# A change to a kernel

A Trainium2 kernel in raw Bass. Each change is traced through the code before it is run; then its result is given, and at the end why.

## The inputs

From the reference program:

~~~python
kernel_name = 'mk_seq_preln_d2_jaxref_r8_1abd85'
~~~

The reference program's inputs, by name, type and shape:

~~~text
L0_attn_z: float32 [2, 1024, 128]
L0_attn_wq: float32 [128, 64]
L0_attn_wk: float32 [128, 64]
L0_attn_wv: float32 [128, 64]
L0_attn_fcq_w: float32 [64, 1024]
L0_attn_fcq_b: float32 [1024]
L0_attn_fck_w: float32 [64, 1024]
L0_attn_fck_b: float32 [1024]
L0_attn_fcv_w: float32 [64, 1024]
L0_attn_fcv_b: float32 [1024]
L0_attn_fco_w: float32 [1024, 128]
L0_attn_fco_b: float32 [128]
L0_ffn_router_w: float32 [8, 128]
L0_ffn_up_proj: float32 [8, 128, 256]
L0_ffn_down_proj: float32 [8, 128, 128]
L1_attn_W_kv_down: float32 [128, 128]
L1_attn_W_k_up: float32 [128, 128]
L1_attn_W_v_up: float32 [128, 128]
L1_attn_W_q: float32 [128, 128]
L1_attn_W_q_rope: float32 [128, 32]
L1_attn_W_k_rope: float32 [128, 32]
L1_attn_W_o: float32 [128, 128]
L1_ffn_Wr1: float32 [128, 32]
L1_ffn_br1: float32 [32]
L1_ffn_Wr2: float32 [32, 8]
L1_ffn_br2: float32 [8]
L1_ffn_Ws1: float32 [128, 512]
L1_ffn_bs1: float32 [512]
L1_ffn_Ws2: float32 [512, 128]
L1_ffn_bs2: float32 [128]
L1_ffn_We1: float32 [8, 128, 512]
L1_ffn_be1: float32 [8, 512]
L1_ffn_We2: float32 [8, 512, 128]
L1_ffn_be2: float32 [8, 128]
~~~

## The kernel

This version passes the check below. Parts that the changes do not touch are left out, as marked.

~~~python
import numpy as np
from contextlib import ExitStack
import concourse.bass as bass
from concourse import mybir
F32 = mybir.dt.float32
F32R = mybir.dt.float32r
U32 = mybir.dt.uint32
ACT = mybir.ActivationFunctionType
ALU = mybir.AluOpType
AX = mybir.AxisListType
ds, ts = bass.ds, bass.ts
P = 128
E = 128
B, T = 2, 1024
N = B * T
NT = N // P
TT = T // P
BLK = 512
# ... lines 19 to 36 left out
        ins = nc.vector.bn_stats(m.stats[:, t, :], m.x[:, t, :])
# ... lines 38 to 40 left out
        ins = nc.vector.bn_aggr(m.mv[:, t, :], m.stats[:, t, :])
# ... lines 42 to 53 left out
        ins = nc.vector.tensor_scalar(m.xn[:, j % 2, t, :], m.x[:, at, :], m.mv[:, at, 0:1], m.rstd[:, at:at + 1],
                                      ALU.subtract, ALU.mult)
# ... lines 56 to 61 left out
        ins = nc.tensor.transpose(tr[j % 2][:, ts(t, P)], m.xn[:, j % 2, t, :], m.ident[:, :])
# ... lines 63 to 69 left out
def l0_prologue(nc, m, d):
    with ExitStack() as ctx:
        def sb(name, shape, dt=F32):
            return ctx.enter_context(nc.sbuf_tensor(name, shape, dt))
        def pb(name, shape):
            return ctx.enter_context(nc.psum_tensor(name, shape, F32))
# ... lines 76 to 96 left out
        def sem(name):
            return m.ctx.enter_context(nc.semaphore(name))
# ... lines 99 to 262 left out
def step_script(n):
    has = step_units(n + 1 < STEPS0, n > 0)
    out = []
    for kt in range(TT):
        for at, part in enumerate((("ST", kt, 0), ("ST", kt, 1), ("PV", kt - 1, 0), ("PV", kt - 1, 1))):
            if part[0] == "ST" or kt or n:
                out.append(part)
            out += [("UNIT",) + u for u in GAPS.get((kt, at), []) if u in has]
# ... lines 271 to 283 left out
def l0_attention(nc, m, d):
    with ExitStack() as ctx:
        def sb(name, shape, dt=F32):
            return ctx.enter_context(nc.sbuf_tensor(name, shape, dt))
        def sem(name):
            return m.ctx.enter_context(nc.semaphore(name))
        R2 = range(2)
        qq = [[sb(f"qq{a}{h}", [P, T], F32R) for h in R2] for a in R2]
        q2 = [[sb(f"q2_{a}{h}", [P, T], F32R) for h in R2] for a in R2]
        prob = [sb(f"prob{s}", [P, 2, T]) for s in range(4)]
        psum_k = [sb(f"psum_k{a}", [P, 2, T]) for a in R2]
# ... lines 295 to 305 left out
        st = [ctx.enter_context(nc.psum_tensor(f"st{h}", [P, BLK], F32)) for h in R2]
        pv = ctx.enter_context(nc.psum_tensor("pv", [P, T], F32))
        work = [ctx.enter_context(nc.psum_tensor(f"work{h}", [P, 2, BLK], F32)) for h in R2]
# ... lines 309 to 312 left out
        st_filled, exp_done, pv_done, ut_ready = sem("st_filled"), sem("exp_done"), sem("pv_done"), sem("ut_ready")
# ... lines 314 to 318 left out
        def _(sp):
# ... lines 320 to 324 left out
            def rows(k, u):
                sp.wait_ge(read, u + 1)
                for h in R2:
# ... lines 328 to 332 left out
            def sums(k, u):
# ... lines 334 to 340 left out
                for hh in R2:
# ... lines 342 to 358 left out
        def _(pool):
            for a in R2:
                for h in R2:
# ... lines 362 to 369 left out
            for n in range(STEPS0):
                total = psum_k[n % 2]
                for kt in range(1, TT):
                    for h in R2:
                        pool.wait_ge(exp_done, 4 * TT * n + 4 * kt + 2 + h + 1)
                        if kt == 1:
                            if h == 0 and n >= 2:
                                pool.wait_ge(filled, place(n - 1, ("l", 0)) + 1)
                            nc.gpsimd.tensor_tensor(total[:, h, :], prob[0][:, h, :], prob[1][:, h, :],
                                                    ALU.add).then_inc(summed, 1)
                        else:
                            pool.wait_ge(summed, per * n + 2 * (kt - 2) + h + 1)
                            nc.gpsimd.tensor_tensor(total[:, h, :], total[:, h, :], prob[kt % 4][:, h, :],
                                                    ALU.add).then_inc(summed, 1)
        @block.scalar
        def _(act):
            def project(k, j, u):
                act.wait_ge(filled, u + 1)
                for h in R2:
# ... lines 389 to 396 left out
            for u, (kind, x) in enumerate(in_psum(FIRST_UNITS)):
                if kind == "q":
                    project(0, x, u)
            for n in range(STEPS0):
                for what, *rest in step_script(n):
# ... lines 402 to 404 left out
                    elif what == "PV":
# ... lines 406 to 408 left out
                    else:
                        kt, j = rest
                        for h in R2:
# ... lines 412 to 415 left out
                            elif n:
                                act.wait_ge(pv_done, 2 * TT * (n - 1) + 2 * (kt + 4) + j + 1)
                                act.wait_ge(summed, 14 * (n - 1) + 2 * (kt + 3) + h + 1)
                            nc.scalar.activation(prob[kt % 4][:, h, ts(j, BLK)], st[h][:, :], ACT.Exp,
                                                 scale=D0 ** -0.5).then_inc(exp_done, 1)
            for j in R2:
                keep_product(STEPS0 - 1, j)
        @block.vector
        def _(v):
            def unit(kind, x, u, k):
                buf = work[u % 2]
                if kind == "q":
                    cols = ts(x, BLK)
                    for h in R2:
                        head = 2 * (k % PAIRS) + h
                        v.wait_ge(hi_done, 4 * k + 2 * x + h + 1)
                        ins = nc.vector.scalar_tensor_tensor(q2[k % 2][h][D0:P, cols], buf[D0:P, h, :],
# ... lines 433 to 435 left out
                elif kind == "s":
                    v.wait_ge(filled, u + 1)
                    nc.vector.reduce_max(mx[:, x % 2, :, x // 2], buf[:, :, :], AX.X).then_inc(read, 1)
# ... lines 439 to 442 left out
                elif kind == "m":
                    v.wait_ge(row_loaded, 80 * k + 16)
                    v.wait_ge(filled, u + 1)
                    nc.vector.scalar_tensor_tensor(mrow[:, :], buf[0:2 * TT, 0, 0:P], -1.0, tcol[:, :],
                                                   ALU.mult, ALU.subtract).then_inc(read, 1)
                elif kind == "l":
                    v.wait_ge(filled, u + 1)
                    nc.vector.tensor_copy(rsum[:, :], buf[:, 0, :]).then_inc(read, 1)
                elif kind == "r":
                    v.wait_ge(sums_moved, 64 * k + 16)
                    nc.vector.reciprocal(inv_c[:, :], sums_c[:, :]).then_inc(inv_ready, 1)
                elif kind == "n":
# ... lines 455 to 457 left out
                else:
                    v.wait_ge(filled, u + 1)
                    out = m.out_t[:, ds(batch(k), T)]
                    nc.vector.tensor_tensor(out, buf[:, :, :].rearrange("p a n -> p (a n)"), out, ALU.add
                                            ).then_inc(read, 1)
            def run(units, base, done, ahead):
                seen = 0
                for kind, x in units:
                    unit(kind, x, base + seen, done if kind in "lrng" else ahead)
# ... lines 467 to 473 left out
        def _(pe):
            def unit(kind, x, u, k):
                buf = work[u % 2]
                if u >= 2:
                    pe.wait_ge(read, u - 1)
                if kind == "q":
                    cols = ds(batch(k) + BLK * x, BLK)
                    for h in R2:
                        head = 2 * (k % PAIRS) + h
                        for part in R2:
                            ins = nc.tensor.matmul(buf[:, h, :],
                                                   m.w_all[:, head, part, :, :].rearrange("p a c -> p (a c)"),
                                                   m.aq[:, cols], start=(part == 0), stop=(part == 1))
                elif kind == "s":
# ... lines 488 to 491 left out
                    nc.tensor.matmul(buf[:, 0, :], qq[k % 2][0][0:D0, ts(t, P)], m.ak[0:D0, keys],
                                     start=True, stop=True)
                    ins = nc.tensor.matmul(buf[:, 1, :], qq[k % 2][1][D0:P, ts(t, P)], m.kb[D0:P, keys],
                                           start=True, stop=True)
                elif kind == "m":
                    pe.wait_ge(mmax_ready, k + 1)
                    ins = nc.tensor.matmul(buf[0:2 * TT, 0, 0:P], mmax[:, :, :].rearrange("p h t -> p (h t)"),
                                           m.ident[:, :], start=True, stop=True)
                elif kind == "l":
                    pe.wait_ge(summed, 14 * (k + 1))
                    for q in range(4):
                        ins = nc.tensor.matmul(buf[32 * q:32 * (q + 1), 0, :], ones[:, :],
                                               psum_k[k % 2][:, q // 2, ts(q % 2, BLK)], start=True, stop=True)
                else:
                    pe.wait_ge(norm_done, k + 1)
                    for j in R2:
                        ins = nc.tensor.matmul(buf[:, j, :], m.g_all[:, k % PAIRS, :], on[:, ts(j, BLK)],
                                               start=True, stop=True)
                ins.then_inc(filled, 1)
            def product(s, kt, j):
                pe.wait_ge(exp_done, 4 * TT * s + 4 * kt + 2 * j + 2)
                if kt == 0 and s:
                    pe.wait_ge(ut_ready, 2 * (s - 1) + j + 1)
                for h in R2:
                    ins = nc.tensor.matmul(pv[D0 * h:D0 * (h + 1), ts(j, BLK)], m.c_all[:, TT * (s // PAIRS) + kt, :],
                                           prob[kt % 4][:, h, ts(j, BLK)],
# ... lines 518 to 520 left out
            for u, (kind, x) in enumerate(in_psum(FIRST_UNITS)):
                unit(kind, x, u, 0)
            for n in range(STEPS0):
                for what, *rest in step_script(n):
# ... lines 525 to 528 left out
                    elif what == "PV":
                        kt, j = rest
                        product(n if kt >= 0 else n - 1, kt % TT, j)
                    else:
# ... lines 533 to 536 left out
                        for h in R2:
                            at = 4 * TT * n + 4 * kt + 2 * j + h
                            if at >= 2:
                                pe.wait_ge(exp_done, at - 1)
# ... lines 541 to 544 left out
            for j in R2:
# ... lines 546 to 549 left out
def residual_out(nc, m, d):
    with ExitStack() as ctx:
        ob = ctx.enter_context(nc.sbuf_tensor("ob", [P, BLK], F32))
        tr = ctx.enter_context(nc.psum_tensor("trr", [P, TPB, P], F32))
        def sem(name):
            return m.ctx.enter_context(nc.semaphore(name))
# ... lines 556 to 587 left out
def split_chunks(m):
    width = 9 * P
    out = []
    for arrays in m.split:
        flat = [a[:, :, :].rearrange("p u d -> p (u d)") for a in arrays]
        size = flat[0].shape[1]
        for at in range(0, size, width):
            out.append([a[:, at:min(at + width, size)] for a in flat])
# ... lines 596 to 600 left out
def router(nc, m, d, layer, w_dram, w1_dram, b1_dram, b2_dram):
    L = str(layer)
    with ExitStack() as ctx:
        def sb(name, shape, dt=F32):
            return ctx.enter_context(nc.sbuf_tensor(name + "_r" + L, shape, dt))
        def sem(name):
            return m.ctx.enter_context(nc.semaphore(name + "_r" + L))
# ... lines 608 to 627 left out
        step, shifted, exp_done, gate_ready = sem("step"), sem("shifted"), sem("exp_done"), sem("gate_ready")
        x_split, w_lead, experts_loaded = sem("x_split"), sem("w_lead"), sem("experts_loaded")
        sources = m.split
        m.split = [(sb(f"whole{n}", lead.shape), lead, rest) for n, (_, lead, rest) in enumerate(sources)]
# ... lines 632 to 637 left out
        def _(sp):
# ... lines 639 to 643 left out
            for (whole, _, _), (src, _, _) in zip(m.split, sources):
# ... lines 645 to 663 left out
        def _(v):
# ... lines 665 to 688 left out
            v.wait_ge(exp_done, 1)
# ... lines 690 to 705 left out
            else:
                nc.vector.tensor_tensor(col[:, 3, :], top[:, :, 1], top[:, :, 0], ALU.subtract).then_inc(shifted, 1)
                v.wait_ge(exp_done, 2)
# ... lines 709 to 724 left out
        def _(act):
# ... lines 726 to 741 left out
            nc.scalar.activation(ex[:, :, :], lg[:, :, :], ACT.Exp).then_inc(exp_done, 1)
            if layer == 1:
                act.wait_ge(shifted, 2)
                nc.scalar.activation(col[:, 7, :], col[:, 3, :], ACT.Exp, scale=1.0 / TOPK).then_inc(exp_done, 1)
# ... lines 746 to 769 left out
def experts0(nc, m, d):
    with ExitStack() as ctx:
        def sb(name, shape, dt=F32):
            return ctx.enter_context(nc.sbuf_tensor(name, shape, dt))
        def pb(name, shape):
            return ctx.enter_context(nc.psum_tensor(name, shape, F32))
        def sem(name):
            return m.ctx.enter_context(nc.semaphore(name))
# ... lines 778 to 863 left out
def l1_prologue(nc, m, d):
    with ExitStack() as ctx:
        def sb(name, shape, dt=F32):
            return ctx.enter_context(nc.sbuf_tensor(name, shape, dt))
        def pb(name, shape):
            return ctx.enter_context(nc.psum_tensor(name, shape, F32))
        def sem(name):
            return m.ctx.enter_context(nc.semaphore(name))
# ... lines 872 to 945 left out
                nc.scalar.copy(m.xt_all[:, ts(j, BLK)], tr[j % 2][:, :]).then_inc(xt_ready, 1)
            copy_xt(0)
            act.wait_ge(loaded, 16 * 8)
            for j in range(NBLK):
                if j + 1 < NBLK:
                    copy_xt(j + 1)
                act.wait_ge(ck_filled, j + 1)
                nc.scalar.copy(m.ck_all[:, ts(j, BLK)], ckp[:, :]).then_inc(ck_ready, 1)
                for u in (2 * j, 2 * j + 1):
                    act.wait_ge(rot_step, u + 1)
                    if u >= 2:
                        act.wait_ge(packed, u - 1)
                    c = 2 + 2 * rotary[u % 2][2]
                    nc.scalar.activation(low[u % 2][:, :], rot[u % 2][:, :], ACT.Copy, scale=m.coef[:, c:c + 1])
                    nc.scalar.copy(hi[u % 2][:, :], rot[u % 2][:, :]).then_inc(hi_ready, 1)
        @block.tensor
        def _(pe):
            transpose_block(nc, pe, m, 0, tr, xn_ready, xt_ready, transposed)
            pe.wait_ge(loaded, 16 * 8)
            for j in range(NBLK):
                if j + 1 < NBLK:
                    transpose_block(nc, pe, m, j + 1, tr, xn_ready, xt_ready, transposed)
                pe.wait_ge(xt_ready, j + 1)
                if j:
                    pe.wait_ge(ck_ready, j)
                nc.tensor.matmul(ckp[:, :], wkv[:, :], m.xt_all[:, ts(j, BLK)], start=True, stop=True
                                 ).then_inc(ck_filled, 1)
                for u in (2 * j, 2 * j + 1):
                    if u % 2:
                        pe.wait_ge(ck_ready, j + 1)
                        if j:
                            pe.wait_ge(v_read, j)
                        for t in range(TPB):
                            ins = nc.tensor.matmul(vp[:, t, :], m.ck_all[:, ts(TPB * j + t, P)], wv[:, :],
                                                   start=True, stop=True)
                        ins.then_inc(v_filled, 1)
                    if u >= 2:
                        pe.wait_ge(r_read, u - 1)
                    src, _, n = rotary[u % 2]
                    for s in range(2):
                        ins = nc.tensor.matmul(rp[u % 2][s][:, :], wrope[:, 2 * n + s, :], src[:, ts(j, BLK)],
                                               start=True, stop=True)
                    ins.then_inc(r_filled, 1)
def q_pieces(kt):
    lo = P * kt
    return [(lo, BLK), (BLK, T)] if lo < BLK else [(lo, T)]
def s_width(t):
    return (t + 1) * P
def streams1():
    scores = [("ST", n, kt, g) for n in range(STEPS1) for kt in range(TT) for g in range(4)]
    values = [("PV", n, kt, x) for n in range(STEPS1) for kt in range(TT) for x in range(len(q_pieces(kt)))]
    maxima = []
    for k in range(STEPS1):
        maxima += [("e", k, t, x) for t in range(TPB) for x in range(2)]
        for x in range(2):
            maxima += [("s", k, t, 2 * x + h) for h in range(2) for t in range(TPB, TT)] + [("m", k, x)]
    projections = [(kind, k, j) for k in range(STEPS1) for j in range(2) for kind in "kq"]
    return [scores, values, maxima, projections, [("t", k) for k in range(STEPS1)]]
def pass_time(width):
    return max(0.2, 0.24 * width / BLK)
def pe_time(item):
    kind = item[0]
    if kind == "ST":
        return sum(pass_time(hi - lo) for lo, hi in q_pieces(item[2]))
    if kind == "PV":
        lo, hi = q_pieces(item[2])[item[3]]
        return 0.15 + 0.95 * (hi - lo) / BLK
    if kind == "e":
        return 2 * pass_time(s_width(item[2]))
    if kind == "s":
        return pass_time(BLK) + pass_time(s_width(item[2]) - BLK)
    return {"k": 1.0, "q": 1.0, "m": 0.2, "t": 0.9}[kind]
def read_time(item):
    kind = item[0]
    if kind == "ST":
        return 0.17 + 0.85 * (T - P * item[2]) / T
    if kind in "es":
        return (2 if kind == "e" else 1) * (0.16 + s_width(item[2]) / 960)
    return {"k": 1.4, "q": 1.4, "m": 0.3, "t": 0.8, "PV": 0.0}[kind]
def banks_of(item):
# ... lines 1026 to 1031 stand in the diff
def plan1():
    queues = [list(s) for s in streams1()]
    order, place, before = [], {}, {}
    free, holder = [0.0] * BANKS, [None] * BANKS
    done, clock = {}, {"PE": 0.0, "ACT": 0.0, "DVE": 0.0, "POOL": 0.0}
    def ready(item):
        kind, n = item[0], item[1]
        if kind == "ST":
            back = TT * n + item[2] - 2
            need = [("row", n, item[3] // 2)]
            need += [("PV", back // TT, back % TT, len(q_pieces(back % TT)) - 1)] * (back >= 0)
        elif kind == "PV":
            need = [("masked", n, item[2])] + [("ut", n - 1)] * (n > 0)
        elif kind in "es":
            half = int(kind == "s")
            need = [("loaded", 4 * n + 2 * half + 1)] + [("freed", n - 2, half)] * (n >= 2)
        elif kind == "m":
            need = [("s", n, TT - 1, 2 * item[2] + h) for h in range(2)]
        elif kind == "t":
            need = [("ut", n)]
        else:
            at = 4 * n + 2 * item[2] + (kind == "q")
            need = [("ST", n - 2, 0, 3)] * (n >= 2) + [("head", at - 2)] * (at >= 2)
        return max([done[x] + TURN for x in need], default=0.0) if all(x in done for x in need) else None
    def choose(item):
        want = banks_of(item)
        sets = [(b,) for b in range(BANKS)] if want == 1 else [(b, b + 1) for b in range(0, BANKS, 2)] if want else [()]
        return min(sets, key=lambda s: (max([free[b] for b in s], default=0.0), -free[s[0] ^ 1] if want == 1 else 0))
    while any(queues):
        found = []
        for q in queues:
            at = ready(q[0]) if q else None
            if at is not None:
                banks = choose(q[0])
# ... lines 1066 to 1073 stand in the diff
        order.append(item)
        place[item] = banks[0] if banks else None
        before[item] = sorted({holder[b] for b in banks if holder[b] is not None})
        end = clock["PE"] = start + pe_time(item)
        if kind == "PV":
            done[item] = end
            if item[2] == TT - 1:
                clock["ACT"] = max(clock["ACT"], end + TURN, done.get(("t", n - 1), 0.0)) + 1.05
                done[("ut", n)] = clock["ACT"]
            continue
        eng = "ACT" if kind in ("ST", "k", "q") else "DVE"
        clock[eng] = max(clock[eng], end + TURN) + read_time(item)
        done[item] = clock[eng]
        for b in banks:
            free[b], holder[b] = clock[eng] + TURN, item
        if kind in "kq":
            maker = "POOL" if n else "DVE"
# ... lines 1091 to 1098 stand in the diff
            done[("row", n, item[2])] = clock["DVE"] + 2.4
    return order, place, before
ROPE_FILLS = [k for k in range(STEPS1) if k % QUADS < 2]
def rope_fills(k):
    return len([f for f in ROPE_FILLS if f <= k])
def l1_attention(nc, m, d):
    with ExitStack() as ctx:
        def sb(name, shape, dt=F32):
            return ctx.enter_context(nc.sbuf_tensor(name, shape, dt))
        def sem(name):
            return m.ctx.enter_context(nc.semaphore(name))
        R2, R4 = range(2), range(4)
        HEAD = 3 * DR
        ROW = HEAD + 3 * D1
        kk = [sb(f"l1_kk{a}", [P, 4, T], F32R) for a in R2]
        qq = [sb(f"l1_qq{a}", [P, 4, T], F32R) for a in R2]
        prob = [sb(f"l1_prob{s}", [P, 4, T]) for s in R2]
        low = [sb(f"l1_low{i}", [P, BLK]) for i in R2]
        hi = [sb(f"l1_hi{i}", [P, BLK], F32R) for i in R2]
        signed = sb("l1_signed", [P, BLK])
        head = [sb(f"l1_head{s}", [P, T], F32R) for s in R2]
        ut = sb("l1_ut", [P, T])
        mx = sb("l1_mx", [P, 4, TT])
        mrow = [sb(f"l1_mrow{pair}", [2 * TT, P], F32R) for pair in R2]
        rs = sb("l1_rs", [P, TT, 4])
        pv = ctx.enter_context(nc.psum_tensor("l1_pv", [P, T], F32))
        banks = [ctx.enter_context(nc.psum_tensor(f"l1_banks{i}", [P, T], F32)) for i in range(BANKS // 2)]
        order, place, before = plan1()
        read_units = [item for item in order if item[0] in "esmt"]
        unit_at = {item: i for i, item in enumerate(read_units)}
        order_at = {item: i for i, item in enumerate(order)}
        cleared, rope_copied, pv_cleared = sem("cleared1"), sem("rope_copied"), sem("pv_cleared1")
        rope_loaded, heads_loaded = ([sem(f"{name}_loaded1{j}") for j in R2] for name in ("rope", "heads"))
        row_loaded = [sem(f"row_loaded1{x}") for x in R2]
        filled, read = sem("work_filled1"), sem("work_read1")
        projected, halves, headed = sem("projected"), sem("halves"), sem("headed")
        rs_ready, signed_done = sem("rs_ready"), sem("signed_done")
        masked = sem("masked")
        st_filled, exp_done, pv_done, ut_ready = sem("st_filled1"), sem("exp_done1"), sem("pv_done1"), sem("ut_ready1")
        block = ctx.enter_context(nc.Block())
        def batch(k):
            return T * (k // QUADS)
# ... lines 1141 to 1146 stand in the diff
            return 4 * k + 2 * j + (kind == "q")
        def await_banks(pe, item):
            for holder in before[item]:
                if holder[0] == "ST":
                    pe.wait_ge(exp_done, score_at(*holder[1:]) + 1)
                elif holder[0] in "kq":
                    pe.wait_ge(halves, head_at(*holder) + 1)
                else:
                    pe.wait_ge(read, unit_at[holder] + 1)
        def after(item, n, kt):
            return item in (("ST", n, kt, 3), ("q", n + 2, kt // TPB)) and order_at[item] == max(
                order_at[("ST", n, kt, 3)], order_at[("q", n + 2, kt // TPB)])
        @block.sync
        def _(sp):
            def load_heads(k, j):
                half = ts(j, BLK)
                if k:
                    sp.wait_ge(heads_loaded[j], 128 * k)
                sp.wait_ge(headed, 4 * k + 2 * j + 2)
                for dst, src in ((kk, head[0]), (qq, head[1])):
                    for h in R4:
                        sp.dma_start(dst[k % 2][HEAD:P, h, half].bitcast(F32),
                                     src[32 * h:32 * (h + 1), half].bitcast(F32)).then_inc(heads_loaded[j], 16)
            def load_rope(k, j):
                sp.dma_start(qq[k % 2][0:HEAD, :, ts(j, BLK)].bitcast(F32),
                             m.qr[0:HEAD, ds(batch(k) + BLK * j, BLK)].unsqueeze(1)
                             .to_broadcast([HEAD, 4, BLK]).bitcast(F32)).then_inc(rope_loaded[j], 16)
            def max_rows(k, x):
                sp.wait_ge(read, unit_at[("m", k, x)] + 1)
                sp.dma_start(qq[k % 2][ROW:ROW + 1, 2 * x:2 * x + 2, :].bitcast(F32), mrow[x][:, :].bitcast(F32)
                             ).then_inc(row_loaded[x], 16)
            for k in R2:
                for j in R2:
                    load_rope(k, j)
                    sp.wait_ge(rope_loaded[j], 16 * (k + 1))
            for k in R2:
                for j in R2:
                    load_heads(k, j)
            for item in order:
                if item[0] == "m":
                    max_rows(item[1], item[2])
                for j, kt in enumerate((TPB - 1, TT - 1)):
                    for n in range(STEPS1 - 2):
                        if after(item, n, kt):
                            sp.wait_ge(st_filled, score_at(n, kt, 3) + 1)
                            if n + 2 in ROPE_FILLS:
                                load_rope(n + 2, j)
                            load_heads(n + 2, j)
            for j in R2:
                sp.wait_ge(rope_loaded[j], 16 * len(ROPE_FILLS))
                sp.wait_ge(heads_loaded[j], 128 * STEPS1)
            for x in R2:
                sp.wait_ge(row_loaded[x], 16 * STEPS1)
        @block.scalar
        def _(act):
            def project(item):
                kind, k, j = item
                at = head_at(*item)
                c = 6 + 2 * (kind == "q")
                one = m.coef[:, 10:11] if kind == "k" else m.coef[:, 11:12]
                act.wait_ge(projected, at + 1)
                if at >= 2:
                    act.wait_ge(headed, at - 1)
                nc.scalar.activation(low[at % 2][:, :], buffer(item), ACT.Identity, scale=m.coef[:, c:c + 1], bias=one)
                nc.scalar.copy(hi[at % 2][:, :], buffer(item)).then_inc(halves, 1)
            def exponential(item):
                _, n, kt, g = item
                act.wait_ge(st_filled, score_at(n, kt, g) + 1)
                if TT * n + kt >= 2:
                    act.wait_ge(pv_done, TT * n + kt - 1)
                nc.scalar.activation(prob[kt % 2][:, g, P * kt:T], buffer(item)[:, P * kt - T:], ACT.Exp,
                                     scale=SCALE1).then_inc(exp_done, 1)
            def keep_product(k):
                act.wait_ge(pv_done, TT * (k + 1))
                if k:
                    act.wait_ge(read, unit_at[("t", k - 1)] + 1)
                nc.scalar.copy(ut[:, :], pv[:, :]).then_inc(ut_ready, 1)
            for g in R4:
                nc.scalar.copy(kk[0][0:HEAD, g, 0:BLK], m.kr[0:HEAD, 0:BLK].bitcast(F32)).then_inc(rope_copied, 1)
            for item in order:
                if item[0] == "ST":
                    exponential(item)
                elif item[0] in "kq":
                    project(item)
                elif item[0] == "PV" and item[2] == TT - 1:
                    keep_product(item[1])
        @block.gpsimd
        def _(pool):
            def copy_rope(k, j):
                for g in R4:
                    nc.gpsimd.tensor_copy(kk[k % 2][0:HEAD, g, ts(j, BLK)],
                                          m.kr[0:HEAD, ds(batch(k) + BLK * j, BLK)].bitcast(F32)
                                          ).then_inc(rope_copied, 1)
            def put_head(item):
                kind, k, j = item
                c, at = 7 + 2 * (kind == "q"), head_at(*item)
                pool.wait_ge(headed, at)
                pool.wait_ge(halves, at + 1)
                nc.gpsimd.tensor_scalar(signed[:, :], hi[at % 2][:, :].bitcast(F32), m.coef[:, c:c + 1], None,
                                        ALU.mult).then_inc(signed_done, 1)
                pool.wait_ge(heads_loaded[j], 128 * k)
# ... lines 1248 to 1258 stand in the diff
            copy_rope(1, 1)
# ... lines 1260 to 1267 stand in the diff
                            pool.wait_ge(st_filled, score_at(n, kt, 3) + 1)
                            copy_rope(n + 2, j)
        @block.vector
        def _(v):
            def put_first_head(item):
                kind, k, j = item
                c, at = 7 + 2 * (kind == "q"), head_at(*item)
                v.wait_ge(halves, at + 1)
                nc.vector.scalar_tensor_tensor(head[kind == "q"][:, ts(j, BLK)], hi[at % 2][:, :].bitcast(F32),
                                               m.coef[:, c:c + 1], low[at % 2][:, :], ALU.mult, ALU.add
                                               ).then_inc(headed, 1)
            def unit(item):
                kind, k = item[:2]
                buf = buffer(item)
                v.wait_ge(filled, unit_at[item] + 1)
# ... lines 1283 to 1289 stand in the diff
                    ins.then_inc(read, 1)
                elif kind == "m":
                    x = item[2]
                    if k:
                        v.wait_ge(row_loaded[x], 16 * k)
                    nc.vector.tensor_scalar(mrow[x][:, :], buf[0:2 * TT, 0:P], -1.0, None, ALU.mult).then_inc(read, 1)
                else:
                    parts = buf.rearrange("p (t g c) -> p t g c", t=TT, g=4)
                    nc.vector.reciprocal(rs[:, :, :], parts[:, :, :, D1]).then_inc(rs_ready, 1)
                    v.wait_ge(rs_ready, k + 1)
                    nc.vector.tensor_tensor(m.attn[:, ds(TT * (k // QUADS), TT), k % QUADS, :, :], parts[:, :, :, 0:D1],
                                            rs[:, :, :].unsqueeze(3).to_broadcast([P, TT, 4, D1]),
                                            ALU.mult).then_inc(read, 1)
            nc.vector.memset(pv[:, :], 0.0).then_inc(pv_cleared, 1)
            for item in order:
                if item[0] in "kq" and item[1] == 0:
                    put_first_head(item)
                elif item[0] in "esmt":
                    unit(item)
        @block.tensor
        def _(pe):
            def score(out, k, g, t, width):
                for lo in range(0, width, BLK):
                    end = min(width, lo + BLK)
                    ins = nc.tensor.matmul(out[:, lo:end], qq[k % 2][:, g, ts(t, P)], kk[k % 2][:, g, lo:end],
                                           start=True, stop=True)
                return ins
            def project(item):
                kind, k, j = item
                w, src = (m.wk_all, m.ck_all) if kind == "k" else (m.wq_all, m.xt_all)
                await_banks(pe, item)
                nc.tensor.matmul(buffer(item), w[:, k % QUADS, :], src[:, ds(batch(k) + BLK * j, BLK)],
                                 start=True, stop=True).then_inc(projected, 1)
            def transposed_scores(item):
                _, n, kt, g = item
                if kt == 0 and g % 2 == 0:
                    pe.wait_ge(row_loaded[g // 2], 16 * (n + 1))
                await_banks(pe, item)
                buf = buffer(item)
                for lo, end in q_pieces(kt):
                    at = lo if kt < TPB else lo - BLK
                    ins = nc.tensor.matmul(buf[:, at:at + end - lo], kk[n % 2][:, g, ts(kt, P)], qq[n % 2][:, g, lo:end],
                                           start=True, stop=True)
                ins.then_inc(st_filled, 1)
            def unit(item):
                kind, k = item[:2]
                await_banks(pe, item)
                buf = buffer(item)
                if kind in "es":
                    if item[2] % TPB == 0 and item[3] == 0:
                        half = int(kind == "s")
                        pe.wait_ge(rope_loaded[half], 16 * rope_fills(k))
# ... lines 1342 to 1349 stand in the diff
                    x = item[2]
                    pe.wait_ge(read, unit_at[("s", k, TT - 1, 2 * x + 1)] + 1)
                    ins = nc.tensor.matmul(buf[0:2 * TT, 0:P], mx[:, 2 * x:2 * x + 2, :].rearrange("p h t -> p (h t)"),
                                           m.ident[:, :], start=True, stop=True)
                else:
                    pe.wait_ge(ut_ready, k + 1)
                    for t in range(TT):
                        ins = nc.tensor.transpose(buf[:, ts(t, P)], ut[:, ts(t, P)], m.ident[:, :])
                ins.then_inc(filled, 1)
# ... lines 1359 to 1365 stand in the diff
                        else:
                            pe.wait_ge(pv_cleared, 1)
                lo, hi_ = q_pieces(kt)[piece]
                for g in R4:
                    ins = nc.tensor.matmul(pv[32 * g:32 * g + 2 * D1, lo:hi_],
                                           m.v_all[:, k // QUADS, k % QUADS, kt, g, :], prob[kt % 2][:, g, lo:hi_],
                                           start=(kt == 0), stop=(kt == TT - 1 or (kt == 3 and lo < BLK)))
                if piece == len(q_pieces(kt)) - 1:
                    ins.then_inc(pv_done, 1)
            for item in order:
                if item[0] == "ST":
                    transposed_scores(item)
                elif item[0] == "PV":
                    product(item)
                elif item[0] in "kq":
                    project(item)
                else:
                    unit(item)
def l1_output(nc, m, d):
    with ExitStack() as ctx:
        wo = ctx.enter_context(nc.sbuf_tensor("wo", [P, E], F32))
        at = [ctx.enter_context(nc.sbuf_tensor(f"at{i}", [P, BLK], F32)) for i in range(2)]
        tr = [ctx.enter_context(nc.psum_tensor(f"tr_o{i}", [P, BLK], F32)) for i in range(2)]
        out = [ctx.enter_context(nc.psum_tensor(f"out_o{i}", [P, TPB, E], F32)) for i in range(2)]
        def sem(name):
            return m.ctx.enter_context(nc.semaphore(name))
        loaded, transposed, at_ready, out_filled, added = (sem("wo_loaded"), sem("tr_o"), sem("at_ready"),
                                                           sem("out_filled"), sem("added_o"))
        block = ctx.enter_context(nc.Block())
        @block.sync
        def _(sp):
            sp.dma_start(wo[:, :], d["wo"]).then_inc(loaded, 16)
        @block.tensor
        def _(pe):
            pe.wait_ge(loaded, 16)
            for j in range(NBLK):
                if j >= 2:
                    pe.wait_ge(at_ready, j - 1)
                for t in range(TPB):
                    src = m.attn[:, TPB * j + t, :, :, :].rearrange("p a b c -> p (a b c)")
                    ins = nc.tensor.transpose(tr[j % 2][:, ts(t, P)], src, m.ident[:, :])
                ins.then_inc(transposed, 1)
                pe.wait_ge(at_ready, j + 1)
                if j >= 2:
                    pe.wait_ge(added, j - 1)
                for t in range(TPB):
                    ins = nc.tensor.matmul(out[j % 2][:, t, :], at[j % 2][:, ts(t, P)], wo[:, :], start=True, stop=True)
                ins.then_inc(out_filled, 1)
        @block.scalar
        def _(act):
            for j in range(NBLK):
                act.wait_ge(transposed, j + 1)
                if j >= 2:
                    act.wait_ge(out_filled, j - 1)
                nc.scalar.copy(at[j % 2][:, :], tr[j % 2][:, :]).then_inc(at_ready, 1)
        @block.vector
        def _(v):
            for j in range(NBLK):
                v.wait_ge(out_filled, j + 1)
                xs = m.x[:, TPB * j:TPB * (j + 1), :]
                nc.vector.tensor_tensor(xs, out[j % 2][:, :, :], xs, ALU.add).then_inc(added, 1)
def experts1(nc, m, d):
    with ExitStack() as ctx:
        def sb(name, shape, dt=F32):
            return ctx.enter_context(nc.sbuf_tensor(name, shape, dt))
        def pb(name, shape):
            return ctx.enter_context(nc.psum_tensor(name, shape, F32))
        def sem(name):
            return m.ctx.enter_context(nc.semaphore(name))
        UNITS = (NEXP + 1) * CH
        R = 5
        s = [sb(f"silu1_{i}", [P, BLK]) for i in range(R)]
        lead = [sb(f"silu1_lead{i}", [P, BLK], F32R) for i in range(R)]
        rest = [sb(f"silu1_rest{i}", [P, BLK], F32R) for i in range(R)]
        ob = sb("ob1", [P, BLK])
        hp = [pb(f"hid1_{i}", [P, BLK]) for i in range(R)]
        out = pb("out1", [P, BLK])
        tr = pb("tr_e1", [P, TPB, P])
        up_done, silu_done, gated, down_done = sem("up_done1"), sem("silu_done1"), sem("gated1"), sem("down_done1")
        lead_done, rest_done = sem("lead_done1"), [sem("rest_done_even"), sem("rest_done_odd")]
# ... lines 1446 to 1525 left out
def build(nc, d):
    with ExitStack() as ctx:
        m = Mem()
        m.ctx = ctx
        def sb(name, shape, dt=F32):
            return ctx.enter_context(nc.sbuf_tensor(name, shape, dt))
# ... lines 1532 to 1534 left out
        with ExitStack() as layer:
            def sl(name, shape, dt=F32):
                return layer.enter_context(nc.sbuf_tensor(name, shape, dt))
# ... lines 1538 to 1549 left out
        with ExitStack() as layer:
            def sl(name, shape, dt=F32):
                return layer.enter_context(nc.sbuf_tensor(name, shape, dt))
# ... lines 1553 to 1562 left out
        with ExitStack() as layer:
            def sl(name, shape, dt=F32):
                return layer.enter_context(nc.sbuf_tensor(name, shape, dt))
# ... lines 1566 to 1578 left out
        with ExitStack() as layer:
            def sl(name, shape, dt=F32):
                return layer.enter_context(nc.sbuf_tensor(name, shape, dt))
# ... lines 1582 to 1677 left out
    ins, feed = {}, {}
# ... lines 1679 to 1681 left out
        ins[name] = nc.dram_tensor("in_" + name, a.shape, _mybir.dt.float32, kind="ExternalInput").ap()
# ... lines 1683 to 1690 left out
~~~

## The check

Each version is built for the chip and then run in the instruction-level simulator with its race detector on. The run must end, and the outputs must be finite and agree with the reference within bounds. A version can fail by a data race, a semaphore race, a deadlock, NaN or inf, wrong values, a read of memory that it has not written, or a refusal by the build. The simulator fills memory that was never written with NaN and refuses most reads of bytes that still belong to an earlier tile.

## Change 1, to the kernel above

~~~diff
--- before.py
+++ after.py
@@ -1026,6 +1026,8 @@
     kind = item[0]
     if kind == "ST":
         return 1 if item[2] >= TPB else 2
+    if kind == "e":
+        return 1 if 2 * s_width(item[2]) <= BLK else 2
     return {"PV": 0, "k": 1, "q": 1, "m": 1}.get(kind, 2)
 BANKS = 6
 TURN = 0.2
@@ -1066,8 +1068,8 @@
                 start = max([clock["PE"], at] + [free[b] for b in banks])
                 eng = "ACT" if q[0][0] in ("ST", "k", "q") else "DVE"
                 waiting = max(0.0, clock[eng] - start)
-                rank = {"PV": 1.0, "k": 0.0, "q": 0.0}.get(q[0][0], waiting)
-                found.append((start + rank * 0.3, len(found), start, q, banks))
+                rank = {"PV": 1.5, "k": 0.6, "q": 0.6}.get(q[0][0], waiting)
+                found.append((start + rank * 0.1, len(found), start, q, banks))
         _, _, start, q, banks = min(found)
         item = q.pop(0)
         kind, n = item[0], item[1]
@@ -1091,8 +1093,8 @@
             made = clock[maker] = max(clock[maker], clock["ACT"] + TURN) + (3.0 if n else 0.8)
             done[("head", 4 * n + 2 * item[2] + (kind == "q"))] = made
             done[("loaded", 4 * n + 2 * item[2] + (kind == "q"))] = made + 3.0
-        if kind == "ST" and item[3] == 3:
-            clock["POOL"] = done[("masked", n, item[2])] = max(clock["POOL"], clock["ACT"] + TURN) + 1.5
+        if kind == "ST":
+            clock["POOL"] = done[("masked", n, item[2])] = max(clock["POOL"], clock["ACT"] + TURN) + 0.5
         if kind == "ST" and item[3] == 3 and item[2] % TPB == TPB - 1:
             done[("freed", n, item[2] // TPB)] = clock["PE"] + 3.0
         if kind == "m":
@@ -1141,6 +1143,9 @@
         def buffer(item):
             b = place[item]
             return banks[b // 2][:, BLK * (b % 2):BLK * (b % 2) + BLK * banks_of(item)]
+        def halves_of(item):
+            size = BLK * banks_of(item) // 2
+            return [buffer(item)[:, ts(h, size)] for h in range(2)]
         def score_at(n, kt, g):
             return 4 * (TT * n + kt) + g
         def head_at(kind, k, j):
@@ -1248,11 +1253,11 @@
                 pool.wait_ge(signed_done, at - 3)
                 nc.gpsimd.tensor_tensor(head[kind == "q"][:, ts(j, BLK)], signed[:, :], low[at % 2][:, :], ALU.add
                                         ).then_inc(headed, 1)
-            def hide_later(n, kt):
-                pool.wait_ge(exp_done, score_at(n, kt, 3) + 1)
-                diagonal = prob[kt % 2][:, :, P * kt:P * (kt + 1)]
-                nc.gpsimd.affine_select(diagonal, diagonal, [[0, 4], [1, P]], ALU.is_ge, 0.0, base=0,
-                                        channel_multiplier=-1).then_inc(masked, 1)
+            def hide_later(n, kt, g):
+                pool.wait_ge(exp_done, score_at(n, kt, g) + 1)
+                diagonal = prob[kt % 2][:, g, P * kt:P * (kt + 1)]
+                nc.gpsimd.affine_select(diagonal, diagonal, [[1, P]], ALU.is_ge, 0.0, base=0, channel_multiplier=-1
+                                        ).then_inc(masked, 1)
             pool.wait_ge(rope_copied, 4)
             copy_rope(0, 1)
             copy_rope(1, 0)
@@ -1260,8 +1265,8 @@
             for item in order:
                 if item[0] in "kq" and item[1]:
                     put_head(item)
-                elif item[0] == "ST" and item[3] == 3:
-                    hide_later(item[1], item[2])
+                elif item[0] == "ST":
+                    hide_later(*item[1:])
                 for j, kt in enumerate((TPB - 1, TT - 1)):
                     for n in range(STEPS1 - 2):
                         if item == ("ST", n, kt, 3) and n + 2 in ROPE_FILLS:
@@ -1283,7 +1288,7 @@
                 if kind in "es":
                     t = item[2]
                     hidden = m.causal[:, T - s_width(t):T]
-                    parts = [(item[3], buf)] if kind == "s" else [(2 * item[3] + h, buf[:, ts(h, BLK)]) for h in R2]
+                    parts = [(item[3], buf)] if kind == "s" else list(zip((2 * item[3], 2 * item[3] + 1), halves_of(item)))
                     for g, scores in parts:
                         ins = nc.vector.tensor_tensor_reduce(scores[:, 0:s_width(t)], scores[:, 0:s_width(t)], hidden, 1.0,
                                                              -3e38, ALU.add, ALU.max, mx[:, g, t:t + 1])
@@ -1342,8 +1347,8 @@
                         pe.wait_ge(rope_copied, 8 * rope_fills(k) - 4 + 4 * half)
                         pe.wait_ge(heads_loaded[half], 128 * (k + 1))
                 if kind == "e":
-                    for h in R2:
-                        ins = score(buf[:, ts(h, BLK)], k, 2 * item[3] + h, item[2], s_width(item[2]))
+                    for h, out in enumerate(halves_of(item)):
+                        ins = score(out, k, 2 * item[3] + h, item[2], s_width(item[2]))
                 elif kind == "s":
                     ins = score(buf, k, item[3], item[2], s_width(item[2]))
                 elif kind == "m":
@@ -1359,7 +1364,7 @@
             def product(item):
                 _, k, kt, piece = item
                 if piece == 0:
-                    pe.wait_ge(masked, TT * k + kt + 1)
+                    pe.wait_ge(masked, 4 * (TT * k + kt + 1))
                     if kt == 0:
                         if k:
                             pe.wait_ge(ut_ready, k)
~~~

### Trace

1. Hunks in order.
   - `banks_of`: an `"e"` item takes 1 bank when `2 * s_width <= BLK`, else 2.
   - Plan rank: weights become 1.5 / 0.6 / 0.6, and the factor becomes 0.1. This alters the order for all engines.
   - Plan `done[("masked", n, kt)]`: set at every ST, cost 0.5, no longer only at `item[3] == 3`.
   - `halves_of`: splits an item's buffer in two.
   - `hide_later`: per head g, on `prob[kt % 2][:, g, ...]`, one `masked` increment each.
   - Pool loop: calls it for every ST.
   - DVE `unit`: reads the halves. PE `unit`: writes the halves.
   - PE `product`: waits for `masked >= 4 * (TT * k + kt + 1)`.

2. Do the halves fit? s_width(0) = 128 and s_width(1) = 256, so t = 0, 1 take one bank. `size = BLK * 1 // 2` = 256 fp32, giving columns 0:256 and 256:512 of a bank. For t = 1 each head fills exactly 256. For t = 2, 3 there are two banks, size = 512, and widths 384 and 512 fit. `choose` gives a one-bank item any b, and `BLK * (b % 2)` places it in the right half of its pair. Shapes agree.

3. Two `start=True` matmuls now share a bank. Does the second destroy the first? The Trainium skill's PSUM page says the first-matmul flag clears bits over the bank and not data, and each matmul here is a complete group, so no later accumulation relies on the cleared bits. DVE reads only after `v.wait_ge(filled, unit_at[item] + 1)`, incremented by the last matmul. The same skill's TensorE page has matmuls completing in program order, so the first half is covered too. Closed.

4. Bank reuse: `before[item]` collects the holders of each chosen bank, and `await_banks` waits on `read`, `exp_done` or `halves` for each. A one-bank `"e"` followed by a two-bank item gives up to two holders, both waited for. Closed by the loop over `before[item]`.

5. The mask operand: `prob[kt % 2][:, g, P*kt:P*(kt+1)]` is [128, 128] in SBUF, with pattern `[[1, P]]`, base 0 and channel multiplier -1. This matches the old pattern with its zero-step head dimension dropped. Pool waits for `exp_done >= score_at(n, kt, g) + 1`, the increment of the very exponential that wrote that head. Successive selects touch different g, so no Q7 core reads another select's output. The operand is legal and ordered.

6. The count: for n = 0, kt = 0, heads 0..3 raise `masked` to 4, and `product` waits for 4. For kt = 3 it waits for 16, and for kt = 7 it waits for 32. Every count includes the head g = 3 select of its kt. The numbers are right provided ST(n, kt, 0..3) all precede PV(n, kt, 0) in PE's own order.

7. Does the plan still guarantee that? PV's need is `[("masked", n, item[2])] + [("ut", n - 1)] * (n > 0)`, and readiness is `all(x in done for x in need)`. Formerly the key appeared only after ST(n, kt, 3) was placed. Now it appears as soon as ST(n, kt, 0) is placed. The scores and values are separate queues, so nothing else makes PV follow g = 1, 2, 3. The guarantee is gone; what remains is whether start times happen to preserve the order.

8. When may g = 2 be placed? Its need is `("row", n, item[3] // 2)` = ("row", 0, 1), set only when item ("m", 0, 1) is placed. In `maxima` the sequence for k = 0 is the eight `"e"` items, eight `"s"` of x = 0, m(0,0), eight `"s"` of x = 1, m(0,1). Heads 0 and 1 need only row (0,0). Between the two rows lie eight `"s"` reads on DVE, at 0.16 + width/960 for widths 640, 768, 896, 1024 twice: 0.83 + 0.96 + 1.09 + 1.23 = 4.11, doubled to about 8.2.

9. The planner's clock by hand, with D the end of the last x = 0 `"s"` read:
   - m(0,0) starts at D+0.2, and its read ends at D+0.9. Row (0,0) is D+3.3, so ST(0,0,0) is ready at D+3.5.
   - The x = 1 `"s"` items start from D+0.4. Their reads run from about D+1.04 to D+9.3 at the earliest, so m(0,1) cannot start before about D+9.5.
   - ST(0,0,0) needs a bank pair. Three `"s"` items hold all six banks, and a pair frees near D+4.1. There its rank is near 0 while `"s"` has `waiting` of about 2, weighted 0.1, so ST wins. It ends near D+4.6, and its ACT read (0.17 + 0.85) ends near D+5.8.
   - ST(0,0,1) takes the next pair near D+5.3, ACT ends near D+7.0, and the key is rewritten to about D+7.7.
   - PV(0,0,0) is then ready near D+7.9, with key D+8.05 (1.5 * 0.1). If g = 1 slipped, PV would be ready even sooner, from g = 0's value.

10. Could something hold PV back past D+9.5? POOL's clock would have to be busy with `put_head` costs of 3.0. The k = 1 projections are four, about 12 in all, and become placeable while the roughly 16 units of `"e"` and x = 0 `"s"` reads run. The k = 2 projections need ("ST", 0, 0, 3), so they cannot be placed yet. PV's banks are `()`, so it needs no free bank. The PE clock is mostly idle, since DVE paces the `"s"` items. The remaining `"s"` items have earlier starts but run out or wait on banks. ST(0,0,2) is not in `found` at all until m(0,1) is placed. The greedy `min(found)` therefore places PV(0,0,0) before m(0,1), and so before ST(0,0,2) and ST(0,0,3).

11. What the machine does with that order: PE reaches `product(("PV", 0, 0, 0))` and executes `pe.wait_ge(masked, 4)`. Only heads 0 and 1 have been scored, so Pool can raise `masked` to at most 2. The third increment needs `exp_done` of g = 2, which needs `st_filled` from PE's ST(0,0,2), further down PE's own stream. The fourth is the same. No other engine increments `masked`. PE waits for its own later instruction, and ACT, Pool, DVE and sync then stall on PE. That is a cycle.

12. Remaining places: the `after` test for sync uses `order_at` of ST g = 3 and the later q, still consistent with order. `exponential` waits `pv_done >= TT*n + kt - 1`, which protects `prob[kt % 2]` from reuse; the per-head selects finish before PV through `masked`. No race is met ahead of the stall.

13. Weighing: the half-bank packing, mask operand and counts hold. The fault is the plan's `masked` key, published at the first head while the kernel waits for all four. The row gap between head pairs makes the wrong order very likely from step 0, and it is fixed when the order is built rather than by run-time timing. The forecast is a deadlock at PE's first `masked` wait. The residual doubt is the hand arithmetic of the planner.

Verdict before the run: it deadlocks (chance of passing: 5 in 100).

### Result

The version deadlocked.

~~~text
DeadlockException: Deadlock detected!
simulate(): machine quiescent with 23 timeline(s) still parked — deadlock:
  core 0 I-10113: parked on SemWait { wait: SyncWait { sync_type: semaphore, id: 204, ant_name: Some("exp_done1"), wait_mode: sem_ge_imm, wait_value: Some(3), wait_reg: None }, receive_overhead_ns: 35 }
  core 0 I-10854: parked on SemWait { wait: SyncWait { sync_type: semaphore, id: 195, ant_name: Some("work_filled1"), wait_mode: sem_ge_imm, wait_value: Some(26), wait_reg: None }, receive_overhead_ns: 7 }
  core 0 I-11427: parked on SemWait { wait: SyncWait { sync_type: semaphore, id: 202, ant_name: Some("masked"), wait_mode: sem_ge_imm, wait_value: Some(4), wait_reg: None }, receive_overhead_ns: 12 }
[cut]
~~~

## Trying a fix

Step 7 found it: the plan's `masked` key is published at the first ST head. The message matches: `masked` is parked at 4 and `exp_done1` at 3, head g = 2's count. The `work_filled1` wait at 26 is `unit_at` 25, m(0,1), still behind that PV in PE's order.

~~~diff
--- before.py
+++ after.py
@@ -1095,5 +1095,7 @@
             done[("loaded", 4 * n + 2 * item[2] + (kind == "q"))] = made + 3.0
         if kind == "ST":
-            clock["POOL"] = done[("masked", n, item[2])] = max(clock["POOL"], clock["ACT"] + TURN) + 0.5
+            clock["POOL"] = max(clock["POOL"], clock["ACT"] + TURN) + 0.5
+            if item[3] == 3:
+                done[("masked", n, item[2])] = clock["POOL"]
         if kind == "ST" and item[3] == 3 and item[2] % TPB == TPB - 1:
             done[("freed", n, item[2] // TPB)] = clock["PE"] + 3.0
~~~

`PV` becomes placeable only after `("ST", n, kt, 3)`, so all four selects counted by `masked` belong to earlier items of the order. Each head still charges 0.5 to the Pool clock, and the per-head selects, half-bank packing and new ranks stay. The new order is untried: a bank or head-load wait could expose a second fault. `before`, `unit_at` and `order_at` all derive from the same order, so that risk looks small. Chance of passing: 88 in 100.

The patched version passed the check.

The run confirms that the build's order no longer stalls and that the outputs pass; the patched version was not run on a chip. The patch cures the fault: `done[("masked", n, item[2])]` waits for head 3, which the kernel's count of four already required, so no overlap is given up, and of the change only the earlier setting of that key is taken back. The ranks and the half-bank packing were not tested alone. Reading unit 25 as m(0,1) assumes TPB = 4, a left-out definition.

## Why change 1 failed

`plan1()` fixes the order in which every engine issues its work. The deciding rule is from the code: an item may be planned only once every item counted by its kernel wait stands earlier, since PE runs its own stream in order. Before the change the guard `if kind == "ST" and item[3] == 3:` on the `masked` key gave that. A chip would hang as well, because the stream itself holds the cycle; not run.

The trace in hindsight. Step 7 decided it, by seeing that the `masked` key now appears at head 0. Steps 8 to 10 supplied the row gap that lets PV slip in, and step 11 gave the cycle.

The recount agrees: the eight x = 1 reads total 8.21, `("m", 0, 1)` can start near D+9.45, and the PV key comes to about D+8.1.

Steps 8 to 10 used TPB = 4, whose definition is left out. Step 9 also guessed at bank occupancy, and step 10 at the load on POOL. The deadlock message settles that doubt, since PV stood before `("m", 0, 1)`. The patched version passed with only the key's guard restored, which confirms step 7.

To carry over. When a planner that fixes engine order has its readiness marks moved to finer pieces, check that each mark, or another need of the waiting item, holds that item back until every item that the kernel's matching wait counts has been placed.
